# A change to a kernel

A Trainium2 kernel in raw Bass. Each change is traced through the code before it is run; then its result is given, and at the end why.

## The inputs

The reference program's inputs, by name, type and shape:

~~~text
x: float32 [4, 256, 256]
itok_BxS_13_99985: int32 [4, 256]
ctx_2048: float32 [4, 256, 256]
L0_attn_kv_k: float32 [32, 128, 256]
L0_attn_kv_v: float32 [32, 128, 256]
L0_attn_Wq: float32 [256, 256]
L0_attn_Wo: float32 [256, 256]
L0_ffn_gate_w: float32 [64, 256]
L0_ffn_w_gate_up: float32 [64, 352, 256]
L0_ffn_w_down: float32 [64, 256, 176]
L0_ffn_ws_gate_up: float32 [704, 256]
L0_ffn_ws_down: float32 [256, 352]
~~~

## The kernel

This version passes the check below. Parts that the changes do not touch are left out, as marked.

~~~python
import numpy as np
import concourse.bass as bass
from concourse import mybir
from contextlib import ExitStack
F32 = mybir.dt.float32
BF16 = mybir.dt.bfloat16
I32 = mybir.dt.int32
U32 = mybir.dt.uint32
ALU = mybir.AluOpType
ACT = mybir.ActivationFunctionType
AX = mybir.AxisListType
P = 128
T, D = 1024, 256
DC = D // P
QT = T // P
HEADS, HD = 16, 16
KV = 4096
KT = KV // P
SCALE = 1.0 / 4.0
EPS = 1e-5
GROUPS = [(0, 0), (0, 1), (0, 2), (1, 0), (1, 1), (2, 0)]
RUNS = [(0, 3), (1, 2), (2, 1)]
ROWS = len(GROUPS) * HD
MROWS = 3
RING = 4
AHEAD = 3
HALF = 512
PAIRS = QT * KV // 1024
FIRST_PAIRS = 6
STEPS = 2 * KT
ROWS_AT = (STEPS - 4, STEPS - 1)
STARTED = 3
SLOTS = 4
SG = STEPS // 4
CHS = [1024, 512]
E1 = 4
F1 = 256
VOCAB = 12500
def attention(nc, ctx, a, oT, keep):
    sb = lambda name, shape, dt: ctx.enter_context(nc.sbuf_tensor(name, shape, dt))
    pb = lambda name, shape: ctx.enter_context(nc.psum_tensor(name, shape, F32))
    sem = lambda name: ctx.enter_context(nc.semaphore(name))
    flat = oT[:, :, :].rearrange("p h t -> p (h t)")
    taken = [0]
    def early(*shape):
        size = int(np.prod(shape))
        view = flat[:, taken[0]:taken[0] + size]
        taken[0] += size
        if len(shape) > 1:
            view = view.rearrange("p (a n) -> p a n", a=shape[0])
        return view
    def early_bf16(*shape):
        size = int(np.prod(shape))
        view = flat[:, taken[0]:taken[0] + size // 2].bitcast(BF16)
        taken[0] += size // 2
        names = {2: ("p (a n) -> p a n", {"a": shape[0]}),
                 3: ("p (a b n) -> p a b n", {"a": shape[0], "b": shape[1] if len(shape) > 2 else 1})}
        return view.rearrange(names[len(shape)][0], **names[len(shape)][1])
    xT = early(DC, T)
    wqT = early(DC, D)
    kstack = [sb(f"kstack{b}", [ROWS + MROWS, KV], BF16) for b in range(RING)]
    qstack = [sb(f"qstack{b}", [ROWS + MROWS, T], BF16) for b in range(RING)]
    ksrc = [[early(CHS[0]) for i in range(4)], [sb(f"ksrc{i}", [P, CHS[1]], F32) for i in range(2)]]
    kres = [[early(CHS[0]) for i in range(2)], [sb(f"kres{i}", [P, CHS[1]], F32) for i in range(2)]]
    kpart = [[early_bf16(3, CHS[0]) for i in range(3)], [sb(f"kpart{i}", [P, 3, CHS[1]], BF16) for i in range(2)]]
    qpart = early_bf16(4, 3, HALF)
    vstage = [sb(f"vstage{b}", [P, KT, HD], F32) for b in range(2)]
    vpad = [sb(f"vpad{b}", [P, KT, 32], F32) for b in range(2)]
    weights = sb("weights", [P, SLOTS, 4, HALF], F32)
    wflat = weights[:, :, :, :].rearrange("p a b n -> p (a b n)")
    keep = dict(keep, ids=wflat[:, 0:T].bitcast(I32), idf=wflat[:, T:2 * T],
                ge=wflat[:, 2 * T:5 * T].rearrange("p (e t) -> p e t", e=3))
    mx4 = sb("mx4", [P, QT, 4], F32)
    mres = sb("mres", [P, QT], F32)
    mres2 = sb("mres2", [P, QT], F32)
    m3 = sb("m3", [P, QT, 3], BF16)
    ident = sb("ident_bf", [P, P], BF16)
    zero = sb("zero", [P, KT * HD], F32)
    Mb = pb("Mb", [P, 2, 1024])
    Sb = pb("Sb", [P, 3, HALF])
    Ob = pb("Ob", [P, HALF])
    Qb = [Mb[:, 0, 0:HALF], Mb[:, 1, 0:HALF], Sb[:, 0, :], Sb[:, 1, :]]
    kparts = nc.dram_tensor("kparts", [3, D, KV], BF16, kind="Internal").ap()
    qparts = nc.dram_tensor("qparts", [3, D, T], BF16, kind="Internal").ap()
    s_x = sem("s_x")
    s_ksrc = [[sem(f"s_ksrc{c}{i}") for i in range(len(ksrc[c]))] for c in range(DC)]
    s_q = sem("s_q")
    s_hm = sem("s_hm")
    s_rl = sem("s_rl")
    s_kp = sem("s_kp")
    s_kpo = sem("s_kpo")
    s_qw = sem("s_qw")
    s_kw = [[sem(f"s_kw{c}{i}") for i in range((4, 2)[c])] for c in range(DC)]
    s_qfirst = sem("s_qfirst")
    s_first = [sem(f"s_first{i}") for i in range(4)]
    s_zero = sem("s_zero")
    s_const = sem("s_const")
    s_stack = [sem(f"s_stack{b}") for b in range(RING)]
    s_vload = [sem(f"s_vload{b}") for b in range(2)]
    s_v = sem("s_v")
    s_mx = sem("s_mx")
    s_mred = sem("s_mred")
    s_mch = sem("s_mch")
    s_mid = sem("s_mid")
    s_m3 = sem("s_m3")
    s_mt = sem("s_mt")
    s_qm = sem("s_qm")
    s_st = sem("s_st")
    s_exp = sem("s_exp")
    s_pv = sem("s_pv")
    s_ot = sem("s_ot")
    s_ids = sem("s_ids")
    block = ctx.enter_context(nc.Block())
    LOADED = 2 * len(RUNS) * 16
    NCHS = [KV // ch for ch in CHS]
    UNITS = [("k", 0), ("k", 1), ("q", 0), ("q", 1)] + [("k", i) for i in range(2, NCHS[0])] + [("q", 2), ("q", 3)]
    def unit(u):
        kind, i = UNITS[u]
        if kind == "q":
            return Qb[i], kres[0][u % 2][:, 0:HALF], [qpart[:, i, part, :] for part in range(3)]
        return ksrc[0][i], kres[0][u % 2], [kpart[0][i % 3][:, part, :] for part in range(3)]
    TURNS = [(0, 0)] + [turn for u in range(len(UNITS)) for turn in ((u + 1, 0), (u, 1)) if turn[0] < len(UNITS)]
    nth_turn = {turn: n + 1 for n, turn in enumerate(TURNS)}
    RING_OF = [(kind, k) for n in range(STEPS)
               for kind, k in [("row", half) for half in range(2) if ROWS_AT[half] == n] + [("block", n)]]
    def bank(kind, k):
        return RING_OF.index((kind, k)) % 3
    LAST_BANKS = [Sb[:, n, :] for n in range(3)] + [Mb[:, n // 2, n % 2 * HALF:(n % 2 + 1) * HALF] for n in range(4)]
    def block_bank(n, last):
        return LAST_BANKS[n % len(LAST_BANKS)] if last else Sb[:, bank("block", n), :]
    def bank_free(h, kind, k):
        at = RING_OF.index((kind, k)) - 3
        kind, k = RING_OF[at]
        before = at < 0
        if kind == "row":
            return s_qm, 2 * (h - before) + 3 + k
        return s_exp, STEPS * (h - before) + k + 1
    @block.sync
    def _(sp):
        def load_chunk(c, i):
            buffers = len(ksrc[c])
            if i >= buffers:
                sp.wait_ge(s_kp, i - buffers + 1)
            sp.dma_start(ksrc[c][i % buffers][:, :], a["kT"][:, c, i * CHS[c]:(i + 1) * CHS[c]]
                         ).then_inc(s_ksrc[c][i % buffers], 16)
        def store_chunk(c, i):
            if c == 0:
                sp.wait_ge(s_rl, nth_turn[UNITS.index(("k", i)), 1])
            else:
                sp.wait_ge(s_kp, i + 1)
            sp.dma_start(kparts[:, c * P:(c + 1) * P, i * CHS[c]:(i + 1) * CHS[c]].rearrange("a p n -> p a n"),
                         kpart[c][i % (3, 2)[c]][:, :, :]).then_inc(s_kw[c][i % (4, 2)[c]], 16)
        def store_q(n):
            sp.wait_ge(s_rl, nth_turn[UNITS.index(("q", n)), 1])
            c, half = n // 2, n % 2
            sp.dma_start(qparts[:, c * P:(c + 1) * P, half * HALF:(half + 1) * HALF].rearrange("a p n -> p a n"),
                         qpart[:, n, :, :]).then_inc(s_qw, 16)
        def first_stack(i):
            sp.wait_ge(s_kw[0][i], 16)
            keys, row = slice(i * CHS[0], (i + 1) * CHS[0]), 0
            for part, n in RUNS:
                sp.dma_start(kstack[0][row:row + n * HD, keys],
                             kparts[part:part + 1, 0:HD, keys].broadcast_to([n, HD, CHS[0]])).then_inc(s_first[i], 16)
                row += n * HD
        def load_stack(h, b):
            row = 0
            for part, n in RUNS:
                rows = slice(row, row + n * HD)
                sp.dma_start(kstack[b][rows, :],
                             kparts[part:part + 1, bass.ds(h * HD, HD), :].broadcast_to([n, HD, KV])
                             ).then_inc(s_stack[b], 16)
                sp.dma_start(qstack[b][rows, :],
                             qparts[0:n, bass.ds(h * HD, HD), :]).then_inc(s_stack[b], 16)
                row += n * HD
        def load_v(h, b):
            sp.dma_start(vstage[b][:, :, :], a["v"][bass.ds(h, 1), :, :].rearrange("o p n -> p (o n)")
                         .rearrange("p (k d) -> p k d", k=KT)).then_inc(s_vload[b], 16)
        sp.dma_start(wqT[:, :, :], a["wqT"]).then_inc(s_x, 16)
        load_chunk(0, 0)
        sp.dma_start(xT[:, :, :], a["xT"]).then_inc(s_x, 16)
        for i in range(1, NCHS[0]):
            load_chunk(0, i)
        sp.dma_start(keep["ids"][:, :], a["ids"].rearrange("(o t) -> o t", o=1).broadcast_to([P, T])).then_inc(s_ids, 16)
        load_v(0, 0)
        load_v(1, 1)
        store_chunk(0, 0)
        store_chunk(0, 1)
        store_q(0)
        store_q(1)
        first_stack(0)
        sp.wait_ge(s_qw, 2 * 16)
        row = 0
        for part, n in RUNS:
            sp.dma_start(qstack[0][row:row + n * HD, :], qparts[0:n, 0:HD, :]).then_inc(s_qfirst, 16)
            row += n * HD
        for i in range(1, NCHS[0]):
            if i + 1 < NCHS[0]:
                store_chunk(0, i + 1)
            first_stack(i)
        for h in range(1, AHEAD):
            load_stack(h, h)
        store_q(2)
        store_q(3)
        for i in range(2):
            load_chunk(1, i)
        for i in range(NCHS[1]):
            if i + 2 < NCHS[1]:
                load_chunk(1, i + 2)
            store_chunk(1, i)
        for i in range(2):
            sp.wait_ge(s_kw[1][i], 16 * (NCHS[1] // 2))
        def head(h, b, stack, v):
            if v:
                sp.wait_ge(s_v, h)
                load_v(h + 1, (b + 1) % 2)
            if stack:
                sp.wait_ge(s_st, h * STEPS)
                load_stack(h + AHEAD, (b + AHEAD) % RING)
        sp.wait_ge(s_qw, 4 * 16)
        load_stack(AHEAD, AHEAD)
        for name in ("x", "woT", "ctxT", "gateT", "swgu", "swd"):
            sp.dma_start(keep[name], a[name]).then_inc(keep["s_ld"], 16)
        for h in range(1, RING):
            head(h, h, True, True)
        with sp.Fori(1, HEADS // RING - 1) as i:
            for b in range(RING):
                head(RING * i + b, b, True, True)
        for h in range(HEADS - RING, HEADS):
            head(h, h % RING, h + AHEAD < HEADS, h + 1 < HEADS)
# ... lines 230 to 233 left out
        def link(ins):
            order[0] += 1
            ins.then_inc(s_kpo, 1)
            pool.wait_ge(s_kpo, order[0])
        def select(m, compare, base=0, pattern=None, fill=1.0):
            link(nc.gpsimd.affine_select(out=m, in_=m, compare_op=compare, fill=fill, base=base,
                                         pattern=pattern or [[-1, m.shape[1]]], channel_multiplier=1))
# ... lines 241 to 258 left out
        def pad_v(h, b, nth, waits):
            pool.wait_ge(s_vload[b], 16 * nth)
            if waits:
                pool.wait_ge(s_pv, SLOTS + (h - 1) * SG)
                pool.wait_ge(s_v, h)
            nc.gpsimd.tensor_tensor(vpad[b][:, :, 0:HD], vstage[b][:, :, :],
                                    zero[:, :].rearrange("p (k d) -> p k d", k=KT), ALU.add).then_inc(s_v, 1)
        pad_v(0, 0, 1, False)
        pool.wait_ge(s_v, 1)
        pool.wait_ge(s_ids, 16)
        link(nc.gpsimd.tensor_copy(keep["idf"], keep["ids"]))
        for e in range(3):
            link(nc.gpsimd.tensor_scalar(keep["ge"][:, e, :], keep["idf"], float((e + 1) * (VOCAB // E1)), None,
                                         ALU.is_ge))
        link(nc.gpsimd.tensor_scalar(keep["mask"][:, 0, :], keep["ge"][:, 0, :], -1.0, 1.0, ALU.mult, ALU.add))
        for e in range(1, 3):
            link(nc.gpsimd.tensor_tensor(keep["mask"][:, e, :], keep["ge"][:, e - 1, :], keep["ge"][:, e, :],
                                         ALU.subtract))
        link(nc.gpsimd.tensor_copy(keep["mask"][:, 3, :], keep["ge"][:, 2, :]))
        for b in range(RING):
            link(nc.gpsimd.memset(kstack[b][ROWS:ROWS + MROWS, :], -1.0))
        pool.sem_inc(s_const, 1)
        pad_v(1, 1, 1, False)
        pool.wait_ge(s_v, 2)
        for i in range(NCHS[1]):
            pool.wait_ge(s_ksrc[1][i % 2], 16 * (i // 2 + 1))
            if i >= 2:
                pool.wait_ge(s_kw[1][i % 2], 16 * (i // 2))
            src, res, part = ksrc[1][i % 2], kres[1][i % 2], kpart[1][i % 2]
            link(nc.gpsimd.tensor_copy(part[:, 0, :], src[:, :]))
            link(nc.gpsimd.tensor_tensor(res[:, :], src[:, :], part[:, 0, :], ALU.subtract))
            link(nc.gpsimd.tensor_copy(part[:, 1, :], res[:, :]))
            nc.gpsimd.tensor_tensor(part[:, 2, :], res[:, :], part[:, 1, :], ALU.subtract).then_inc(s_kp, 1)
            pool.wait_ge(s_kp, i + 1)
        for h in range(2, RING):
            pad_v(h, h % 2, h // 2 + 1, True)
        with pool.Fori(1, HEADS // RING) as i:
            for b in range(RING):
                pad_v(RING * i + b, b % 2, 2 * i + b // 2 + 1, True)
    @block.scalar
    def _(act):
        for u, second in TURNS:
            (kind, i), (src, res, part) = UNITS[u], unit(u)
            if second:
                act.wait_ge(s_rl, nth_turn[u, 0])
                nc.scalar.activation(part[1], res[:, :], ACT.Copy).then_inc(s_hm, 1)
            else:
                if kind == "q":
                    act.wait_ge(s_q, i + 1)
                else:
                    act.wait_ge(s_ksrc[0][i], 16)
                    if i >= 3:
                        act.wait_ge(s_kw[0][i - 3], 16)
                nc.scalar.activation(part[0], src[:, :], ACT.Copy).then_inc(s_hm, 1)
        def move_rows(h, b, half):
            act.wait_ge(s_mt, 2 * h + half + 1)
            nc.scalar.activation(qstack[b][ROWS:ROWS + MROWS, half * HALF:(half + 1) * HALF],
                                 Sb[ROWS:ROWS + MROWS, bank("row", half), :], ACT.Copy).then_inc(s_qm, 1)
        def exps(h, first, end, last=False):
            for n in range(first, end):
                g = n // 4
                act.wait_ge(s_st, STEPS * h + n + 1)
                if n % 4 == 0:
                    act.wait_ge(s_pv, SLOTS + SG * h + g - (SLOTS - 1))
                nc.scalar.activation(weights[:, g % SLOTS, n % 4, :], block_bank(n, last), ACT.Exp, scale=SCALE
                                     ).then_inc(s_exp, 1)
        def move_sums(h, half):
            act.wait_ge(s_pv, SLOTS + SG * h + (half + 1) * SG // 2)
            nc.scalar.activation(oT[:, bass.ds(h, 1), half * HALF:(half + 1) * HALF].rearrange("p o n -> p (o n)"),
                                 Ob[:, :], ACT.Copy).then_inc(s_ot, 1)
        def head(h, b, last):
            exps(h, STARTED, KT + STARTED, last)
            move_sums(h, 0)
            exps(h, KT + STARTED, ROWS_AT[0], last)
            if not last:
                move_rows(h + 1, (b + 1) % RING, 0)
            exps(h, ROWS_AT[0], ROWS_AT[1], last)
            if not last:
                move_rows(h + 1, (b + 1) % RING, 1)
            exps(h, ROWS_AT[1], STEPS, last)
            if not last:
                exps(h + 1, 0, STARTED)
            move_sums(h, 1)
        for half in range(2):
            move_rows(0, 0, half)
        exps(0, 0, STARTED)
        with act.Fori(0, HEADS // RING - 1) as i:
            for b in range(RING):
                head(RING * i + b, b, False)
        for h in range(HEADS - RING, HEADS):
            head(h, h % RING, h == HEADS - 1)
    @block.vector
    def _(dve):
        nc.vector.memset(zero[:, :], 0.0).then_inc(s_zero, 1)
        for u, second in TURNS:
            src, res, part = unit(u)
            if second:
                dve.wait_ge(s_hm, nth_turn[u, 1])
                dve.wait_ge(s_rl, nth_turn[u, 0])
                nc.vector.tensor_tensor(part[2], res[:, :], part[1], ALU.subtract).then_inc(s_rl, 1)
            else:
                dve.wait_ge(s_hm, nth_turn[u, 0])
                if u >= 2:
                    dve.wait_ge(s_rl, nth_turn[u - 2, 1])
                nc.vector.tensor_tensor(res[:, :], src[:, :], part[0], ALU.subtract).then_inc(s_rl, 1)
        def link(ins, count):
            ins.then_inc(s_mch, 1)
            dve.wait_ge(s_mch, count)
        CHAIN = 3
        def high_part(h, first):
            if not first:
                dve.wait_ge(s_mt, 2 * h)
            dve.wait_ge(s_mred, PAIRS * (h + 1))
            link(nc.vector.tensor_reduce(mres[:, :], mx4[:, :, :], AX.X, ALU.max), CHAIN * h + 1)
            nc.vector.tensor_copy(m3[:, :, 0], mres[:, :]).then_inc(s_mch, 1)
        def middle_part(h):
            dve.wait_ge(s_mch, CHAIN * h + 2)
            link(nc.vector.tensor_tensor(mres2[:, :], mres[:, :], m3[:, :, 0], ALU.subtract), CHAIN * h + 3)
            nc.vector.tensor_copy(m3[:, :, 1], mres2[:, :]).then_inc(s_mid, 1)
        def low_part(h):
            dve.wait_ge(s_mid, h + 1)
            nc.vector.tensor_tensor(m3[:, :, 2], mres2[:, :], m3[:, :, 1], ALU.subtract).then_inc(s_m3, 1)
        def maxima(h, first, chain):
            for j in range(PAIRS):
                qt, kc = (j % QT, j // QT) if first else (j // 4, j % 4)
                dve.wait_ge(s_mx, PAIRS * h + j + 1)
                nc.vector.tensor_reduce(mx4[:, qt, kc:kc + 1], Mb[:, j % 2, :], AX.X, ALU.max).then_inc(s_mred, 1)
                if chain and j == 0:
                    middle_part(h - 1)
                if chain and j == 1:
                    low_part(h - 1)
            high_part(h, first)
        maxima(0, True, False)
        middle_part(0)
        low_part(0)
        maxima(1, False, False)
        with dve.Fori(0, HEADS // RING - 1) as i:
            for b in range(RING):
                maxima(RING * i + b + 2, False, True)
        for h in range(HEADS - RING + 2, HEADS):
            maxima(h, False, True)
        middle_part(HEADS - 1)
        low_part(HEADS - 1)
    @block.tensor
    def _(pe):
        pe.wait_ge(s_x, 32)
        for n in range(4):
            c, half = n // 2, n % 2
            for k in range(DC):
                last = nc.tensor.matmul(Qb[n], wqT[:, k, c * P:(c + 1) * P],
                                        xT[:, k, half * HALF:(half + 1) * HALF], start=(k == 0), stop=(k == DC - 1))
            last.then_inc(s_q, 1)
        def pair(h, b, j, u, first):
            if u == 0 and not (first and j < 2):
                pe.wait_ge(s_mred, PAIRS * h + j - 1)
            qt, kc = (j % QT, j // QT) if first else (j // 4, j % 4)
            if first and u == 0 and qt == 0:
                pe.wait_ge(s_first[kc], len(RUNS) * 16)
            k0 = kc * 1024 + u * HALF
            last = nc.tensor.matmul(Mb[:, j % 2, u * HALF:(u + 1) * HALF], qstack[b][0:ROWS, qt * P:(qt + 1) * P],
                                    kstack[b][0:ROWS, k0:k0 + HALF], start=True, stop=True)
            if u == 1:
                last.then_inc(s_mx, 1)
        def max_rows(h, half):
            for qt in range(4):
                last = nc.tensor.matmul(Sb[ROWS:ROWS + MROWS, bank("row", half), qt * P:(qt + 1) * P], m3[:, 4 * half + qt, :],
                                        ident[:, :], start=True, stop=True)
            last.then_inc(s_mt, 1)
        def weigh(h, b, g):
            half, s = g // (SG // 2), g % (SG // 2)
            if s == 0:
                if g == 0:
                    pe.wait_ge(s_v, h + 1)
                pe.wait_ge(s_ot, 2 * h + half + 1)
            pe.wait_ge(s_exp, STEPS * h + 4 * g + 4)
            for c in range(4):
                last = nc.tensor.matmul(Ob[32 * c:32 * c + 32, :], vpad[b % 2][:, 4 * s + c, :],
                                        weights[:, g % SLOTS, c, :], start=(s == 0), stop=(s == SG // 2 - 1),
                                        skip_group_check=True)
            last.then_inc(s_pv, 1)
        def steps(h, b, nth, left, first, end):
            for n in range(first, end):
                half, kt = n // KT, n % KT
                if n in ROWS_AT and left >= 1:
                    if n == ROWS_AT[0]:
                        pe.wait_ge(s_m3, h + 2)
                    part = ROWS_AT.index(n)
                    pe.wait_ge(*bank_free(h, "row", part))
                    max_rows(h + 1, part)
                if n % KT == 0:
                    pe.wait_ge(s_qm, 2 * h + half + 1)
                if left < 1 and n >= 3:
                    if n >= len(LAST_BANKS):
                        pe.wait_ge(s_exp, STEPS * h + n - len(LAST_BANKS) + 1)
                elif not (isinstance(h, int) and h == 0 and n < 3):
                    pe.wait_ge(*bank_free(h, "block", n))
                elif n == 1:
                    pe.wait_ge(s_qm, 2)
                nc.tensor.matmul(block_bank(n, left < 1), kstack[b][:, kt * P:(kt + 1) * P],
                                 qstack[b][:, half * HALF:(half + 1) * HALF], start=True, stop=True
                                 ).then_inc(s_st, 1)
                j = n // 2 + FIRST_PAIRS
                if j < PAIRS and left >= 1:
                    pair(h + 1, (b + 1) % RING, j, n % 2, False)
                elif left >= 2:
                    if j == PAIRS and n % 2 == 0:
                        stacked(b + 2, nth)
                    pair(h + 2, (b + 2) % RING, j - PAIRS, n % 2, False)
                if left >= 1 and n >= 5 and n % 4 == 1:
                    weigh(h, b, n // 4 - 1)
                if left < 1 and n >= 8 and n % 4 == 0:
                    weigh(h, b, n // 4 - 2)
        def stacked(b, nth):
            pe.wait_ge(s_stack[b % RING], LOADED * (nth + b // RING - (b % RING == 0)))
        def head(h, b, nth, left):
            steps(h, b, nth, left, STARTED, STEPS)
            if left >= 1:
                b1, nth1 = (b + 1) % RING, nth + (b + 1) // RING
                steps(h + 1, b1, nth1, left - 1, 0, STARTED - 1)
                weigh(h, b, SG - 1)
                steps(h + 1, b1, nth1, left - 1, STARTED - 1, STARTED)
            else:
                weigh(h, b, SG - 2)
                weigh(h, b, SG - 1)
        pe.wait_ge(s_qfirst, len(RUNS) * 16)
        for j in range(PAIRS):
            for u in range(2):
                pair(0, 0, j, u, True)
        pe.wait_ge(s_rl, len(TURNS))
        pe.wait_ge(s_const, 1)
        pe.wait_ge(s_m3, 1)
        for half in range(2):
            max_rows(0, half)
        stacked(1, 1)
        for j in range(FIRST_PAIRS):
            for u in range(2):
                pair(1, 1, j, u, False)
        pe.sem_inc(s_pv, SLOTS)
        pe.sem_inc(s_ot, 1)
        steps(0, 0, 1, 2, 0, STARTED)
        with pe.Fori(0, HEADS // RING - 1) as i:
            for b in range(RING):
                head(RING * i + b, b, i + 1, 2)
        for h in range(HEADS - RING, HEADS):
            head(h, h % RING, h // RING + 1, min(2, HEADS - 1 - h))
def project_and_experts(nc, ctx, oT, keep):
    sb = lambda name, shape, dt: ctx.enter_context(nc.sbuf_tensor(name, shape, dt))
    sem = lambda name: ctx.enter_context(nc.semaphore(name))
    banks = [ctx.enter_context(nc.psum_tensor(f"bank{i}", [P, 2, HALF], F32)) for i in range(4)]
    x, woT, ctxT, mask, ident = (keep[n] for n in ("x", "woT", "ctxT", "mask", "ident"))
    den = sb("den", [P, 4, P], F32)
    rden = sb("rden", [P, P], F32)
    rres = sb("rres", [P, P], F32)
    rpart = sb("rpart", [P, 3, P], BF16)
    rrow = sb("rrow", [3 * HEADS, T], BF16)
    att = sb("att", [P, DC, T], F32)
    stats = sb("stats", [P, QT, 6], F32)
    mv = sb("mv", [P, QT, 2], F32)
    var = sb("var", [P, QT], F32)
    std = sb("std", [P, QT], F32)
    rstd = sb("rstd", [P, QT], F32)
    x1 = sb("x1", [P, QT, D], F32)
    x1T = sb("x1T", [P, DC, T], F32)
    silu = sb("silu", [P, 2, HALF], F32)
    hid = oT[:, 0:E1 * 2, :].rearrange("p (e f) t -> p e f t", f=2)
    xm = oT[:, E1 * 2:E1 * 4, :].rearrange("p (e c) t -> p e c t", c=DC)
    s_den = sem("s_den")
    s_rden = sem("s_rden")
    s_rrow = sem("s_rrow")
    s_u = sem("s_u")
    s_uc = sem("s_uc")
    s_r = sem("s_r")
    s_dch = sem("s_dch")
    s_att = sem("s_att")
    s_proj = sem("s_proj")
    s_sum = sem("s_sum")
    s_var = sem("s_var")
    s_std = sem("s_std")
    s_x1 = sem("s_x1")
    s_tr = sem("s_tr")
    s_x1T = sem("s_x1T")
    s_xm = [sem("s_xmd"), sem("s_xmp")]
    s_z = sem("s_z")
    s_si = sem("s_si")
    s_h = sem("s_h")
    s_y = sem("s_y")
    s_x2 = sem("s_x2")
    block = ctx.enter_context(nc.Block())
    SPREAD = T // P
    HT = QT // 2
    def order_of_z():
        for half in range(2):
            for e in range(E1):
                for f in range(2):
                    yield e, half, f
    @block.sync
    def _(sp):
        for g in range(4):
            sp.dma_start(den[:, g, :], oT[32 * g + HD:32 * g + HD + 1, :, :]).then_inc(s_den, 16)
        sp.wait_ge(s_rden, 1)
        for part in range(3):
            sp.dma_start(rrow[part * HEADS:(part + 1) * HEADS, :].rearrange("h (c t) -> h c t", c=SPREAD),
                         rpart[:, part, :]).then_inc(s_rrow, 16)
    @block.gpsimd
    def _(pool):
        for qt in range(QT):
            pool.wait_ge(s_x1T, qt + 1)
            t = slice(qt * P, (qt + 1) * P)
            for e in (2, 3):
                m = mask[:, e, t].rearrange("p (o t) -> p o t", o=1).broadcast_to([P, DC, P])
                nc.gpsimd.tensor_tensor(xm[:, e, :, t], x1T[:, :, t], m, ALU.mult).then_inc(s_xm[1], 1)
                pool.wait_ge(s_xm[1], 2 * qt + e - 1)
    @block.scalar
    def _(act):
        for c in range(DC):
            act.wait_ge(s_u, c + 1)
            nc.scalar.activation(att[:, c, :], banks[c][:, :, :].rearrange("p a n -> p (a n)"), ACT.Copy
                                 ).then_inc(s_uc, 1)
        def root(nth, half):
            h = slice(half * HT, (half + 1) * HT)
            act.wait_ge(s_var, 2 * nth + half + 1)
            nc.scalar.activation(std[:, h], var[:, h], ACT.Sqrt).then_inc(s_std, 1)
        for half in range(2):
            root(0, half)
        for qt in range(QT):
            act.wait_ge(s_tr, qt + 1)
            nc.scalar.activation(x1T[:, :, qt * P:(qt + 1) * P], banks[2 + qt % 2][:, 0, 0:D]
                                 .rearrange("p (c n) -> p c n", c=DC), ACT.Copy).then_inc(s_x1T, 1)
        for n in range(4 * E1):
            act.wait_ge(s_z, n + 1)
            if n >= 2:
                act.wait_ge(s_h, n - 1)
            nc.scalar.activation(silu[:, n % 2, :], banks[n % 4][:, 0, :], ACT.Silu).then_inc(s_si, 1)
        for half in range(2):
            root(1, half)
    @block.vector
    def _(dve):
        order = [0]
        def link(ins, wait=True):
            order[0] += 1
            ins.then_inc(s_dch, 1)
            if wait:
                dve.wait_ge(s_dch, order[0])
        dve.wait_ge(s_den, 64)
        link(nc.vector.tensor_tensor(den[:, 0:2, :], den[:, 0:2, :], den[:, 2:4, :], ALU.add))
        link(nc.vector.tensor_tensor(den[:, 0, :], den[:, 0, :], den[:, 1, :], ALU.add))
        link(nc.vector.reciprocal(rden[:, :], den[:, 0, :]))
        link(nc.vector.tensor_copy(rpart[:, 0, :], rden[:, :]))
        link(nc.vector.tensor_tensor(rres[:, :], rden[:, :], rpart[:, 0, :], ALU.subtract))
        link(nc.vector.tensor_copy(rpart[:, 1, :], rres[:, :]))
        nc.vector.tensor_tensor(rpart[:, 2, :], rres[:, :], rpart[:, 1, :], ALU.subtract).then_inc(s_rden, 1)
        dve.wait_ge(s_uc, DC)
        for n in range(2 * DC):
            half, c = n // DC, n % DC
            t = slice(half * HALF, (half + 1) * HALF)
            dve.wait_ge(s_r, n + 1)
            nc.vector.tensor_tensor(att[:, c, t], banks[2 + c][:, half, :], att[:, c, t], ALU.mult
                                    ).then_inc(s_att, 1)
        def norm(nth, ready, bank_of, base, out, done):
            for half in range(2):
                tiles = range(half * HT, (half + 1) * HT)
                h = slice(half * HT, (half + 1) * HT)
                for qt in tiles:
                    dve.wait_ge(ready, qt + 1)
                    nc.vector.tensor_tensor(base[:, qt, :], bank_of(qt), base[:, qt, :], ALU.add).then_inc(s_sum, 1)
                    dve.wait_ge(s_sum, nth * QT + qt + 1)
                    link(nc.vector.bn_stats(stats[:, qt, :], base[:, qt, :]), wait=(qt == tiles[-1]))
                for qt in tiles:
                    link(nc.vector.bn_aggr(mv[:, qt, :], stats[:, qt, :]), wait=(qt == tiles[-1]))
                nc.vector.tensor_scalar(var[:, h], mv[:, h, 1], EPS, None, ALU.add).then_inc(s_var, 1)
                dve.wait_ge(s_std, 2 * nth + half + 1)
                link(nc.vector.reciprocal(rstd[:, h], std[:, h]))
                for qt in tiles:
                    nc.vector.tensor_scalar(out[:, qt, :], base[:, qt, :], mv[:, qt, 0:1], rstd[:, qt:qt + 1],
                                            ALU.subtract, ALU.mult).then_inc(done, 1)
        norm(0, s_proj, lambda qt: banks[qt % 2][:, 0, 0:D], x, x1, s_x1)
        for qt in range(QT):
            dve.wait_ge(s_x1T, qt + 1)
            t = slice(qt * P, (qt + 1) * P)
            for e in (0, 1):
                m = mask[:, e, t].rearrange("p (o t) -> p o t", o=1).broadcast_to([P, DC, P])
                nc.vector.tensor_tensor(xm[:, e, :, t], x1T[:, :, t], m, ALU.mult).then_inc(s_xm[0], 1)
        for n, (e, half, f) in enumerate(order_of_z()):
            dve.wait_ge(s_si, n + 1)
            nc.vector.tensor_tensor(hid[:, e, f, half * HALF:(half + 1) * HALF], banks[n % 4][:, 0, :],
                                    silu[:, n % 2, :], ALU.mult).then_inc(s_h, 1)
        dve.wait_ge(s_x1, QT)
        norm(1, s_y, lambda qt: banks[qt % 2][:, 1, 0:D], x1, x, s_x2)
    @block.tensor
    def _(pe):
        for c in range(DC):
            for half in range(2):
                for j in range(2):
                    for q in range(4):
                        last = nc.tensor.matmul(banks[c][32 * q:32 * q + 32, half, :], keep["pick"][:, j, :],
                                                oT[:, 8 * c + 2 * q + j, half * HALF:(half + 1) * HALF],
                                                start=(j == 0), stop=(j == 1), skip_group_check=True)
            last.then_inc(s_u, 1)
        pe.wait_ge(s_rrow, 3 * 16)
        for n in range(2 * DC):
            half, c = n // DC, n % DC
            nc.tensor.matmul(banks[2 + c][:, half, :], keep["spread"][:, 8 * c:8 * c + 8, :]
                             .rearrange("h q m -> h (q m)"), rrow[:, half * HALF:(half + 1) * HALF],
                             start=True, stop=True).then_inc(s_r, 1)
        for qt in range(QT):
            if qt % (QT // 2) == 0:
                pe.wait_ge(s_att, DC * (qt // (QT // 2) + 1))
            if qt >= 2:
                pe.wait_ge(s_sum, qt - 1)
# ... lines 668 to 688 left out
        for qt in range(QT):
# ... lines 690 to 693 left out
            for e in range(E1):
                for f in range(2):
                    last = nc.tensor.matmul(banks[qt % 2][:, 1, 0:D], hid[:, e, f, qt * P:(qt + 1) * P],
                                            ctxT[:, e, f, :], start=(e == 0 and f == 0), stop=(e == E1 - 1 and f == 1))
            last.then_inc(s_y, 1)
NE, FFN, TOPK = 64, 176, 6
FC = FFN // 2
SF = 2 * FFN
SFC = SF // FC
UNROLL = 4
TILES = -(-((T * TOPK + NE * (P - 1)) // P) // UNROLL) * UNROLL
ALL = TILES + UNROLL
PICKS = QT * TOPK
ROW = D + NE
FP16 = mybir.dt.float16
def mixture(nc, ctx, a, keep, out):
    sb = lambda name, shape, dt: ctx.enter_context(nc.sbuf_tensor(name, shape, dt))
    pb = lambda name, shape: ctx.enter_context(nc.psum_tensor(name, shape, F32))
    sem = lambda name: ctx.enter_context(nc.semaphore(name))
    x2, gateT, swgu, swd, ident, iota, before, upto, onesb, onesf = (keep[n] for n in (
        "x", "gateT", "swgu", "swd", "ident", "iota", "before", "upto", "onesb", "onesf"))
# ... lines 715 to 777 left out
    A = [pb(f"A{b}", [P, HALF]) for b in range(2)]
    G = [pb(f"G{b}", [P, HALF]) for b in range(2)]
    H = [pb(f"H{b}", [P, HALF]) for b in range(2)]
    Y = [pb(f"Y{b}", [P, HALF]) for b in range(2)]
    count_row, count_col, end_col = A[1][:, 0:NE], A[1][0:NE, NE:NE + 1], A[1][0:NE, NE + 1:NE + 2]
    owner_all, found_at = A[1][:, P:P + ALL], A[1][:, 2 * P:2 * P + ALL]
    SHARED = [(G[0], G[1]), (H[1], A[0])]
    rows = nc.dram_tensor("rows", [T, ROW], F32, kind="Internal").ap()
    sums = [nc.dram_tensor(f"sums{b}", [T + P, D], F32, kind="Internal").ap() for b in range(2)]
# ... lines 787 to 841 left out
    ROUNDS = TILES // UNROLL
    LEAST = T * TOPK // P // UNROLL
    HT = QT // 2
    SPAN = 4
# ... lines 846 to 862 left out
    def round_of(n, r):
        return (n - r) // UNROLL + 1
    def added(n, r):
        return 8 * n - (8 * (r % 2) + 16)
    def after(engine, s, value, n, first):
        if not (isinstance(n, int) and n < first):
            engine.wait_ge(s, value)
    @block.sync
# ... lines 871 to 879 left out
        def load_weights(n, r):
            e = sp.value_load(owner[0:1, bass.ds(n, 1)], min_val=0, max_val=NE - 1)
            sp.dma_start(wgu[r][:, :], a["wgu"][bass.ds(e, 1), :, :].rearrange("o p n -> p (o n)")).then_inc(s_w[r], 16)
            sp.dma_start(wd[r][:, :], a["wd"][bass.ds(e, 1), :, :].rearrange("o p n -> p (o n)")).then_inc(s_w[r], 16)
# ... lines 884 to 887 left out
        def step(n, r):
            sp.wait_ge(s_dn, n + 1)
            sp.sem_inc(s_all, 1)
            load_weights(n + UNROLL, r)
# ... lines 892 to 912 left out
        def link(ins):
            order[0] += 1
            ins.then_inc(s_po, 1)
            pool.wait_ge(s_po, order[0])
# ... lines 917 to 921 left out
        def shared(qt):
            b = qt % 2
            pool.wait_ge(s_ss, 2 * (qt + 1))
            if qt >= 2:
                pool.wait_ge(s_st, qt - 1)
            nc.gpsimd.tensor_tensor(shid[b][:, :], ssilu[b][:, :], sup[b][:, :], ALU.mult).then_inc(s_sh, 1)
            pool.wait_ge(s_sh, qt + 1)
# ... lines 929 to 937 left out
        def gather(r):
            nc.gpsimd.indirect_dma_start(xg[r][:, :], None, rows, bass.IndirectOffsetOnAxis(ap=src[r][:, :], axis=0)
                                         ).then_inc(s_xg[r], 16)
# ... lines 941 to 945 left out
        def step(n, r):
            pool.wait_ge(s_tx, n + 1)
            pool.wait_ge(s_ws, n + 1)
            pool.wait_ge(s_src, n + UNROLL + 1)
            pool.sem_inc(s_go, 1)
            gather(r)
            pool.wait_ge(s_yc, n + 1)
            pool.wait_ge(s_dst, n + 1)
            after(pool, s_add[r % 2], added(n, r) + 16, n, 2)
            pool.sem_inc(s_go, 1)
            nc.gpsimd.indirect_dma_start(sums[r % 2], bass.IndirectOffsetOnAxis(ap=dst[r][:, :], axis=0), yt[r][:, :], None,
                                         compute_op=ALU.add).then_inc(s_add[r % 2], 16)
# ... lines 958 to 971 left out
        def shared_gate(qt):
            b = qt % 2
            gate, up = SHARED[b]
            act.wait_ge(s_sg, 2 * qt + 1)
            if qt >= 2:
                act.wait_ge(s_sh, qt - 1)
            nc.scalar.activation(ssilu[b][:, :], gate[:, 0:SF], ACT.Silu).then_inc(s_ss, 1)
            act.wait_ge(s_sg, 2 * qt + 2)
            nc.scalar.activation(sup[b][:, :], up[:, 0:SF], ACT.Copy).then_inc(s_ss, 1)
        def put_source(n, r):
            nc.scalar.activation(src[r][:, :], source[:, bass.ds(n, 1)], ACT.Copy).then_inc(s_src, 1)
# ... lines 983 to 996 left out
        def put_target(n, r):
            after(act, s_add[r % 2], added(n, r), n, UNROLL)
            nc.scalar.activation(dst[r][:, :], target[:, bass.ds(n, 1)], ACT.Copy).then_inc(s_dst, 1)
        def move(n, b):
            act.wait_ge(s_tx, n + 1)
            after(act, s_gu, n - 1, n, 2)
            nc.scalar.activation(xgT[b][:, :], A[b][:, 0:D], ACT.Copy).then_inc(s_xT, 1)
        def gate(n, b):
            act.wait_ge(s_gu, n + 1)
            after(act, s_h, n - 1, n, 2)
            nc.scalar.activation(silu[b][:, :], G[b][:, 0:FFN], ACT.Silu).then_inc(s_si, 1)
# ... lines 1008 to 1010 left out
        def step(n, r):
            gate(n + 1, (r + 1) % 2)
            move(n + 2, r % 2)
            act.wait_ge(s_xg[r], 16 * round_of(n, r))
            put_source(n + UNROLL, r)
            put_target(n, r)
# ... lines 1017 to 1029 left out
        def link(ins, wait=True):
            order[0] += 1
            ins.then_inc(s_ch, 1)
            if wait:
                dve.wait_ge(s_ch, order[0])
# ... lines 1035 to 1101 left out
        def multiply(n, b):
            dve.wait_ge(s_si, n + 1)
            after(dve, s_th, n - 1, n, 2)
            nc.vector.tensor_tensor(hid[b][:, :], G[b][:, FFN:2 * FFN], silu[b][:, :], ALU.mult).then_inc(s_h, 1)
# ... lines 1106 to 1137 left out
        def deviations(b):
            h = slice(b * HT, (b + 1) * HT)
            dve.wait_ge(s_std, b + 1)
            link(nc.vector.reciprocal(rstd[:, h], std[:, h]))
# ... lines 1142 to 1151 left out
    def _(pe):
# ... lines 1153 to 1165 left out
        def shared_gate(qt):
            if qt >= 2:
                pe.wait_ge(s_ss, 2 * (qt - 1))
            for w in range(2):
                for c in range(DC):
                    last = nc.tensor.matmul(SHARED[qt % 2][w][:, 0:SF], x2T[:, c, qt * P:(qt + 1) * P],
                                            swgu[:, c, w * SF:(w + 1) * SF], start=(c == 0), stop=(c == DC - 1))
                last.then_inc(s_sg, 1)
        def shared_turn(qt):
            pe.wait_ge(s_sh, qt + 1)
            if qt >= 1:
                pe.wait_ge(s_shT, qt)
            for f in range(SFC):
                last = nc.tensor.transpose(H[0][0:FC, f * P:(f + 1) * P], shid[qt % 2][:, f * FC:(f + 1) * FC], ident)
            last.then_inc(s_st, 1)
        def shared_down(qt):
            if qt >= 1:
                pe.wait_ge(s_acc, qt)
            pe.wait_ge(s_shT, qt + 1)
            for f in range(SFC):
                last = nc.tensor.matmul(Y[0][:, 0:D], shidT[:, f * P:(f + 1) * P], swd[:, f, :],
                                        start=(f == 0), stop=(f == SFC - 1))
            last.then_inc(s_sy, 1)
        def ranks():
            pe.wait_ge(s_any, 1)
            for qt in range(QT):
                for s in range(qt + 1):
                    nc.tensor.matmul(Y[1][:, qt * NE:(qt + 1) * NE], before if s == qt else onesb, anyj[:, s, :],
                                     start=(s == 0), stop=(s == qt))
            for s in range(QT):
                nc.tensor.matmul(count_row, onesb, anyj[:, s, :], start=(s == 0), stop=(s == QT - 1))
            for s in range(QT):
                last = nc.tensor.matmul(count_col, anyj[:, s, :], onesb[:, 0:1], start=(s == 0), stop=(s == QT - 1))
            last.then_inc(s_rank, 1)
        def find(n):
            pe.wait_ge(s_oh, n // QT + 1 + n + 1)
            nc.tensor.matmul(found_at, is_row[:, n, :], is_tile[:, n, :], start=(n == 0), stop=(n == PICKS - 1)
                             ).then_inc(s_fd, 1)
        SOUGHT = {QT - 3: (0, 2), QT - 2: (2, 3), QT - 1: (3, TOPK)}
# ... lines 1205 to 1223 left out
        def turn_rows(n, r, b):
            pe.wait_ge(s_xg[r], 16 * round_of(n, r))
            after(pe, s_xT, n - 1, n, 2)
            for c in range(DC):
                last = nc.tensor.transpose(A[b][:, c * P:(c + 1) * P], xg[r][:, c * P:(c + 1) * P], ident)
            last.then_inc(s_tx, 1)
        def gate_up(n, r, b):
            pe.wait_ge(s_w[r], 32 * round_of(n, r))
            pe.wait_ge(s_xT, n + 1)
            after(pe, s_h, n - 1, n, 2)
            for c in range(DC):
                last = nc.tensor.matmul(G[b][:, 0:2 * FFN], xgT[b][:, c * P:(c + 1) * P],
                                        wgu[r][:, c * 2 * FFN:(c + 1) * 2 * FFN], start=(c == 0), stop=(c == DC - 1))
            last.then_inc(s_gu, 1)
# ... lines 1238 to 1257 left out
def program(nc, a, out):
    with ExitStack() as whole:
        def kept(name, shape, dt=F32):
            t = whole.enter_context(nc.sbuf_tensor(name, shape, dt))
            return t[tuple(slice(None) for _ in shape)]
        keep = {
# ... lines 1264 to 1278 left out
            "s_ld": whole.enter_context(nc.semaphore("s_ld")),
        }
        with nc.sbuf_tensor("oT", [P, HEADS, T], F32) as oT:
# ... lines 1282 to 1287 left out
def kernel(x, itok_BxS_13_99985, ctx_2048, L0_attn_kv_k, L0_attn_kv_v, L0_attn_Wq, L0_attn_Wo, L0_ffn_gate_w,
# ... lines 1289 to 1313 left out
    a = {n: nc.dram_tensor(n + "_in", v.shape, mybir.dt.from_np(v.dtype), kind="ExternalInput").ap()
         for n, v in arrays.items()}
    out = nc.dram_tensor("out", (P, QT, D), F32, kind="ExternalOutput").ap()
# ... lines 1317 to 1320 left out
~~~

## The check

Each version is built for the chip and then run in the instruction-level simulator with its race detector on. The run must end, and the outputs must be finite and agree with the reference within bounds. A version can fail by a data race, a semaphore race, a deadlock, NaN or inf, wrong values, a read of memory that it has not written, or a refusal by the build. The simulator fills memory that was never written with NaN and refuses most reads of bytes that still belong to an earlier tile.

## Change 1, to the kernel above

~~~diff
--- before.py
+++ after.py
@@ -26,7 +26,7 @@
 AHEAD = 3
 HALF = 512
 PAIRS = QT * KV // 1024
-FIRST_PAIRS = 6
+FIRST_PAIRS = 3
 STEPS = 2 * KT
 ROWS_AT = (STEPS - 4, STEPS - 1)
 STARTED = 3
~~~

### Trace

1. The diff has one hunk. `FIRST_PAIRS` goes from 6 to 3. It is used in the tensor queue of `attention`: in the prologue loop `for j in range(FIRST_PAIRS)` that issues `pair(1, 1, j, u, False)`, and in `j = n // 2 + FIRST_PAIRS` inside `steps`. It touches `Mb`, `s_mx`, `s_mred`, and the position of `stacked(b + 2, nth)`. No shape or allocation changes.

2. Constants: `PAIRS` = 8 * 4096 / 1024 = 32, `KT` = 32, `STEPS` = 64, `ROWS_AT` = (60, 63), `STARTED` = 3.

3. Does every head still get 32 pairs? In head 0, n = 0, 1 gives j = 3, and n = 57 gives j = 31, so head 1 receives pairs 3..31 after 0..2 from the prologue. For n = 58..63, j is 32, 33, 34, so head 2 receives pairs 0, 1, 2. Head 1 then starts with j = 3 for head 2. Coverage is complete: each head gets 32 increments of `s_mx`, in order.

4. Are the two halves of `Mb` still guarded? `pair` waits `s_mred` at `PAIRS * h + j - 1` when u == 0. For head 1, j = 3, the value is 34, meaning head 0's 32 reductions plus head 1's pairs 0 and 1 are done. The slot j % 2 = 1 was last read for pair 1, so the wait covers it. At the transition, head 2 pair 0 waits for 63, which covers head 1 pair 30, the last user of slot 0. Closed by that `pe.wait_ge(s_mred, ...)`.

5. Are the stacks for head 2 ready at the first read? `stacked(b + 2, nth)` fires when j == PAIRS and n % 2 == 0, now n = 58 instead of 52. For b = 0 it waits `s_stack[2]` at 96 * (1 + 0 - 0) = 96, and `load_stack(2, 2)` issues six transfers of 16. That closes, and those transfers wait on nothing from head 0's late steps.

6. What does the wait at the row steps need? At n == 60 with left >= 1, `steps` does `pe.wait_ge(s_m3, h + 2)`. For h = 0 the value is 2. `s_m3` is raised only by `low_part`, once per head: `low_part(0)` gives 1 and `low_part(1)` gives 2.

7. When does `low_part(1)` run? `maxima(1, False, False)` does not chain and ends with `high_part(1, False)`, whose `s_mt` wait of 2 is met by the two initial `max_rows(0, half)`. The loop then calls `maxima(2, False, True)` first. There, j = 0 waits `s_mx` at 32 * 2 + 0 + 1 = 65, reduces, and calls `middle_part(1)`. Then j = 1 waits `s_mx` at 66, reduces, and only then, by `if chain and j == 1`, calls `low_part(1)`.

8. Which pairs of head 2 has the tensor queue issued before n = 60? By step 3, n = 58 (u = 0) and n = 59 (u = 1) issue pair 0, bringing `s_mx` to 65. Pair 1 would be issued at n = 60 (u = 0) and n = 61 (u = 1), and `s_mx` rises only with u == 1. Within n = 60 the `s_m3` wait stands above the `pair` call, in the same in-order instruction stream. So `s_mx` stays at 65 when that wait is reached.

9. With the old value, pair 0 of head 2 sat at n = 52, 53 and pair 1 at n = 54, 55, so 66 was reached well before n = 60. With 3, VectorE waits for `s_mx` 66, which needs TensorE past n = 61, and TensorE waits for `s_m3` 2, which needs VectorE past 66. Could anything else raise either one? `s_mx` has `pair` as its only incrementer, and `s_m3` only `low_part`. The cycle is closed.

10. Is the path really taken at h = 0? The prologue runs `steps(0, 0, 1, 2, 0, STARTED)`, and the `Fori` body's first trip runs `head(0, 0, 1, 2)`, hence `steps(..., 2, 3, 64)` with left = 2. Both conditions hold. ScalarE meanwhile finishes exps up to n = 59 and stops in `move_rows(1, ...)` on `s_mt`, which also needs TensorE.

11. Is another fault met earlier? `mx4[:, 0, 0]` for head 2 is written after the read of `mx4` in `high_part(1)` completed through its `link`. `mres` is rewritten only in a later `high_part`. The earlier steps keep the same waits on `Sb` and `weights`. Nothing earlier appears. The omitted lines do not raise `s_mx` or `s_m3` in any printed engine's role for this loop.

12. Weighing: the cyclic wait at n = 60 of head 0 depends on program order alone, so it arises on every schedule. The forecast is a deadlock between TensorE and VectorE in the first head.

Verdict before the run: it deadlocks (chance of passing: 2 in 100).

### Result

The version deadlocked.

~~~text
DeadlockException: Deadlock detected!
simulate(): machine quiescent with 8 timeline(s) still parked — deadlock:
  Core 0: PE waits for DVE, DVE waits for PE.
  The program has branches, so an instruction said to be still to come may never run.
  Core 0: PE is stuck at I-4215 (RegisterAlu, just before kernel.py:424): s_m3 (Sem138) is 1 and must be >= 2. DVE I-2846 (TensorTensor, kernel.py:380) would add 1, but comes 1 instruction after I-2844, where DVE is stuck; 6 more instructions would add to it.
  Core 0: DVE is stuck at I-2844 (TensorReduce, kernel.py:385): s_mx (Sem134) is 65 and must be >= 66. PE I-3755 (Matmult, kernel.py:418) adds 1 on each pass of its loop, and PE is stuck in that loop at I-4215; 219 more instructions would add to it.
  Core 0: SP is stuck at I-157 (DMACopy, kernel.py:169): s_st (Sem141) is 60 and must be >= 64. PE I-3754 (Matmult, kernel.py:457) adds 1 on each pass of its loop, and PE is stuck in that loop at I-4215; 508 more instructions would add to it.
  Core 0: PL is stuck at I-549 (EventSemaphore, just before kernel.py:264): s_pv (Sem143) is 18 and must be >= 20. PE I-3785 (Matmult, kernel.py:435) adds 1 on each pass of its loop, and PE is stuck in that loop at I-4215; 127 more instructions would add to it.
  Core 0: ACT is stuck at I-956 (Activation, kernel.py:315): s_mt (Sem139) is 2 and must be >= 3. PE I-4220 (Matmult, kernel.py:424) would add 1, but comes 4 instructions after I-4215, where PE is stuck; 13 more instructions would add to it
~~~

## Trying a fix

Steps 7 to 9 found this fault. PE at `kernel.py:424` holds `s_m3` at 1 of 2, and DVE at `kernel.py:385` holds `s_mx` at 65 of 66. The repair must make `low_part(h - 1)` need only pair 0, the last pair before n = 60, with `FIRST_PAIRS` kept at 3.

~~~diff
--- before.py
+++ after.py
@@ -386,5 +386,4 @@
                 if chain and j == 0:
                     middle_part(h - 1)
-                if chain and j == 1:
                     low_part(h - 1)
             high_part(h, first)
~~~

Pair 0 of head h + 2 ends at n = 59 and brings `s_mx` to the count that j = 0 needs, so `s_m3` reaches h + 2 without anything from n = 60 onward. `low_part` still waits for `s_mid`, and the readers of the old `m3` were awaited through `s_mt` in `high_part`. Increments per head are unchanged. Heads 14 and 15 need no later pair. The margin is one pair, but it rests on program order, so a second fault seems unlikely. Chance of passing: 94 in 100.

The patched version passed the check.

The run confirms that `low_part(h - 1)` right after `middle_part(h - 1)` ends the deadlock, with `FIRST_PAIRS` kept at 3; the patched version was not run on a chip. It gives up the j = 1 reduction between the two calls, which stood in front of the wait for `s_mid`. "The repair must make" is too strong: `low_part` needs no pair of head h, and both calls could also stand before the j = 0 reduction. "The margin is one pair" is wrong as well: the patched order needs one pair before n = 60 and has exactly one, so no pair is to spare.

## Why change 1 failed

The rule comes from the code: a wait must not stand, in one instruction stream, ahead of the work that its increment depends on. Before the change, `FIRST_PAIRS = 6` put pair 1 of head 2 at n = 54 and 55, ahead of the row steps. A chip would be harmed too (not run): the Trainium skill's page on debugging hangs names an unsatisfiable set of semaphore waits as a cause of hangs.

The trace in hindsight. The forecast was right. Steps 7 and 8 decided it, step 9 closed the cycle in both directions, and step 10 showed that head 0 takes the path with left = 2; these steps hold.

Step 11 spoke of omitted lines without seeing them; the stop with both semaphores at the forecast values agrees with it. Slot reuse in step 4 and stack readiness in step 5 were not tested past the stop in the failing version. The patched version ran the later heads with the same slot waits and the same place of `stacked`, and passed.

To carry over. When a prefetch distance in a software pipeline is shortened, recompute the step at which the next stage's first items are issued, and check that every item another engine must see before signalling back is issued ahead of the wait for that signal.
